# A change to a kernel

A Trainium2 kernel in Tile for eight cores. Each change is traced through the code before it is run; then its result is given, and at the end why.

## The inputs

From the reference program:

~~~python
kernel_name = 'mk_conv_preact_d1_conv_nchw768_r2_e411df'
_drawn_inputs = setup_float32
def setup_float32(seed: int=0):
    np.random.seed(seed)
    _w = jnp.asarray
    def _rec_inputs():
        import jax
        import jax.numpy as jnp
        _gk = jax.random.key(0)
        x = -0.0002221 + 1 * jax.random.normal(jax.random.fold_in(_gk, 1), (32, 384, 32, 32), jnp.float32)
        return x
    x = _rec_inputs()
    def _L0_conv_setup():
        import jax, jax.numpy as jnp
        import numpy as np
        DIM = 384
        HEADS = 12
        B, C, H, W = (32, DIM, 32, 32)
        key = jax.random.key(0)
        k1, k2, k3, k4 = jax.random.split(key, 4)
        x = jax.random.normal(k1, (B, C, H, W), dtype=jnp.float32)
        scale = 1.0 / np.sqrt(DIM)
        qkv_w = jax.random.normal(k2, (DIM, DIM), dtype=jnp.float32) * scale
        temp = jnp.ones((HEADS, 1), dtype=jnp.float32)
        out_w = jax.random.normal(k3, (DIM, DIM), dtype=jnp.float32) * scale
        out_b = jax.random.normal(k4, (DIM,), dtype=jnp.float32) * 0.01
        return {'x': x, 'qkv_w': qkv_w, 'temp': temp, 'out_w': out_w, 'out_b': out_b}
    _L0_conv_all = _L0_conv_setup()
    _L0_conv_in = {k: v for k, v in _L0_conv_all.items() if k in ('qkv_w', 'temp', 'out_w', 'out_b')}
    del _L0_conv_all
    return {'x': x, 'L0_conv_qkv_w': _L0_conv_in['qkv_w'], 'L0_conv_temp': _L0_conv_in['temp'], 'L0_conv_out_w': _L0_conv_in['out_w'], 'L0_conv_out_b': _L0_conv_in['out_b']}
def setup_float32(seed=0):
    import zlib
    import numpy as np
    out = dict(_drawn_inputs(seed))
    spreads = {'L0_conv_temp': (1.0, 0.6)}
    factors = {'L0_conv_out_b': 6.263}
    for name, (base, spread) in spreads.items():
        noise = np.random.default_rng([zlib.crc32(name.encode()), seed]).standard_normal(out[name].shape)
        drawn = base * np.exp(spread * noise) if base else spread * noise
        out[name] = jnp.asarray(drawn.astype(out[name].dtype))
    for name, factor in factors.items():
        out[name] = (out[name] * factor).astype(out[name].dtype)
    return out
def setup_inputs():
    return {k: jnp.asarray(v).astype(jnp.bfloat16) for k, v in setup_float32(0).items()}
~~~

## The kernel

This version passes the check below.

~~~python
from contextlib import ExitStack
from concourse import mybir
from concourse.libnrt import PhysicalAddress, get_dma_mask_from_physical, logical_to_physical_core_id
BF = mybir.dt.bfloat16
F32 = mybir.dt.float32
I32 = mybir.dt.int32
ET = mybir.EngineType
ALU = mybir.AluOpType
ACTF = mybir.ActivationFunctionType
AX = mybir.AxisListType
NB = 4
NLAND = 2
NWARM = 11
NPRE = 2
PIECES = [[[(0, 1), (1, 3)], [(0, 2), (2, 3)]]] * 2 + [[[(0, 3)], [(0, 2), (2, 3)]]] * (NB - 3) + [[[(0, 3)], [(0, 3)]]]
SEM = {}
for _b in range(NB):
    for _u in range(2):
        for _k, _ in PIECES[_b][_u]:
            for _s in range(7):
                SEM[_b, _s, _u, _k] = len(SEM)
FREE = len(SEM)
def input_shard_spec():
    return {"x": (("core_a", "core_b", "hbm"), None, None, None)}
def _route(src, dst, node):
    return PhysicalAddress.from_phys(dst, node_id=node), get_dma_mask_from_physical(src, dst)
def kernel(tc, ins, outs):
    nc = tc.nc
    V, A, T, P = nc.vector, nc.scalar, nc.tensor, nc.gpsimd
    out = outs[0]
    o4 = out.rearrange("b (p k) (u v) w -> b u p k (v w)", k=3, u=2)
    x = ins["x"].rearrange("b (p k) h w -> b p k (h w)", k=3)
    with ExitStack() as es:
        cp = es.enter_context(tc.sbuf_pool(name="const", bufs=1))
        sb = es.enter_context(tc.sbuf_pool(name="sb", bufs=2))
        s1 = es.enter_context(tc.sbuf_pool(name="s1", bufs=1))
        ps = es.enter_context(tc.psum_pool(name="ps", bufs=1))
        def big(tag="e"):
            return ps.tile([128, 512], F32, tag=tag, name=tag, bufs=3)
        def small(shape, dt):
            return ps.tile(shape, dt, tag="sm", name="sm", bufs=2)
        xt = [cp.tile([128, 3, 1024], BF, name=f"x{b}") for b in range(NB)]
        land = [[cp.tile([128, 2, 1536], BF, name=f"land{r}_{s}") for s in range(7)] for r in range(NLAND)]
        qn = cp.tile([128, 3, 384], BF, name="qn")
        on = cp.tile([128, 3, 384], BF, name="on")
        tb = cp.tile([128, 12], BF, name="tb")
        bb = cp.tile([128, 3], BF, name="bb")
        for k in range(3):
            for u in range(2):
                nc.sync.dma_start(out=xt[0][:, k, u * 512:u * 512 + 512], in_=x[0, :, k, u * 512:u * 512 + 512])
        nc.sync.dma_start(out=qn[:], in_=ins["L0_conv_qkv_w"].rearrange("(j p) c -> p j c", p=128))
        nc.sync.dma_start(out=on[:], in_=ins["L0_conv_out_w"].rearrange("(p k) c -> p k c", k=3))
        nc.sync.dma_start(out=tb[:], in_=ins["L0_conv_temp"].rearrange("h o -> (h o)").partition_broadcast(128))
        nc.sync.dma_start(out=bb[:], in_=ins["L0_conv_out_b"].rearrange("(p k) -> p k", k=3))
        for b in range(1, NB):
            nc.sync.dma_start(out=xt[b][:], in_=x[b])
        ident = cp.tile([128, 128], BF, name="ident")
        G = cp.tile([128, 128], F32, name="G")
        Gd = cp.tile([128, 128], F32, name="Gd")
        Ga = cp.tile([128, 128], F32, name="Ga")
        msk = cp.tile([128, 3, 12], F32, name="msk")
        msk2 = cp.tile([128, 2, 12], F32, name="msk2")
        E = cp.tile([128, 384], BF, name="E")
        ones = cp.tile([128, 128], BF, name="ones")
        wrm = cp.tile([128, 512], BF, name="wrm")
        eps5 = cp.tile([128, 2], F32, name="eps5")
        eps8 = cp.tile([128, 24], F32, name="eps8")
        zero = cp.tile([1, 128], BF, name="zero")
        mhalf = cp.tile([128, 1], F32, name="mhalf")
        scr = cp.tile([128, 1], F32, name="scr")
        piTs = [cp.tile([128, 1024], BF, name=f"piT{i}") for i in range(2)]
        V.memset(wrm[:].bitcast(F32), 0.5)
        V.memset(scr[:], 1.0)
        V.memset(eps5[:, 0:1], 0.0)
        V.memset(eps5[:, 1:2], 1e-5)
        V.memset(eps8[:], 1e-8)
        V.memset(mhalf[:], -0.5)
        V.memset(ones[:], 1.0)
        V.memset(zero[:], 0.0)
        for t in piTs:
            V.memset(t[:].bitcast(F32), 0.0)
        ND = 2176.0 / 3072.0
        def band(t, pattern, mult, width):
            P.affine_select(out=t, in_=t, compare_op=ALU.is_ge, fill=0.0, base=0, pattern=pattern, channel_multiplier=mult)
            P.affine_select(out=t, in_=t, compare_op=ALU.is_ge, fill=0.0, base=width - 1,
                            pattern=[[-s, n] for s, n in pattern], channel_multiplier=-mult)
        P.memset(ident[:], 1.0)
        band(ident[:], [[-1, 128]], 1, 1)
        P.memset(G[:], 0.25)
        band(G[:].rearrange("p (g f) -> p g f", f=4), [[-4, 32], [0, 4]], 1, 4)
        P.tensor_scalar(out=Gd[:], in0=G[:], scalar1=ND, scalar2=None, op0=ALU.mult)
        P.tensor_scalar(out=Ga[:], in0=G[:], scalar1=1.0 / 3072.0, scalar2=None, op0=ALU.mult)
        P.memset(msk[:], 1.0)
        band(msk[:], [[128, 3], [-32, 12]], 1, 32)
        def late_consts():
            P.memset(msk2[:], 1.0)
            band(msk2[:].rearrange("p a (j h) -> p (a j) h", h=4), [[0, 6], [-32, 4]], 1, 32)
            P.memset(E[:], 1.0)
            band(E[:], [[1, 384]], -32, 32)
        bias = cp.tile([128, 3], F32, name="bias")
        maskt = cp.tile([128, 3, 12], F32, name="maskt")
        w1T = cp.tile([128, 3, 384], BF, name="w1T")
        w2T = cp.tile([128, 3, 3, 128], BF, name="w2T")
        cc = es.enter_context(tc.collective(replica_groups=[list(range(8))],
                                            shared_outs=[t[:] for lr in land for t in lr],
                                            sems=FREE + NB - NLAND))
        def warm(n, rhs=None):
            if n:
                pd = big()
                for _ in range(n):
                    T.matmul(pd[:], lhsT=wrm[:, :128], rhs=wrm[:] if rhs is None else rhs, start=True, stop=True)
        def bn(b, st, pieces, lo, hi):
            for n in range(lo, hi):
                k, a, e = pieces[n]
                V.bn_stats(out=st[:, n], in_=xt[b][:, k, a:e])
        FULL = [(k, u * 512, u * 512 + 512) for k in range(3) for u in range(2)]
        PART = [(0, 0, 512), (1, 0, 512), (1, 512, 640), (2, 0, 512), (2, 512, 1024)]
        def fold(b, st, pg):
            mv = sb.tile([128, 2], F32, name="mv")
            nm = sb.tile([128, 1], F32, name="nm")
            ve = sb.tile([128, 1], F32, name="ve")
            rs = sb.tile([128, 1], F32, name="rs")
            mh = sb.tile([128, 2], BF, name="mh")
            gs = sb.tile([128, 2], F32, name="gs")
            wp = sb.tile([128, 3, 384], BF, name="wp")
            def aggr():
                V.bn_aggr(out=mv[:], in_=st[:, 0:6 if b else 5])
            def ex2():
                V.scalar_tensor_tensor(out=mv[:, 1:2], in0=mv[:, 0:1], scalar=mv[:, 0:1], in1=mv[:, 1:2],
                                       op0=ALU.mult, op1=ALU.add)
            def group():
                if b:
                    T.matmul(pg[:], lhsT=G[:], rhs=eps5[:], start=True, stop=False)
                T.matmul(pg[:], lhsT=(G if b else Gd)[:], rhs=mv[:], start=False, stop=True)
            def evac():
                V.tensor_scalar(out=nm[:], in0=pg[:, 0:1], scalar1=pg[:, 0:1], scalar2=-1.0, op0=ALU.mult, op1=ALU.mult)
            def msq():
                V.tensor_copy(gs[:], pg[:])
            def var():
                V.tensor_scalar(out=ve[:], in0=nm[:], scalar1=pg[:, 1:2], scalar2=1e-5, op0=ALU.add, op1=ALU.max)
                P.tensor_tensor(out=rs[:], in0=ve[:], in1=mhalf[:], op=ALU.pow)
            def mhi():
                V.tensor_copy(mh[:, 0:1], gs[:, 0:1])
            def mlo():
                V.tensor_tensor(out=mh[:, 1:2], in0=gs[:, 0:1], in1=mh[:, 0:1], op=ALU.subtract)
            def scale():
                for k in range(3):
                    V.tensor_scalar(out=wp[:, k], in0=w1T[:, k], scalar1=rs[:], scalar2=None, op0=ALU.mult)
            return (wp, mh), [aggr, ex2, group, evac, msq, var, mhi, mlo, scale]
        def stats0():
            xb = xt[0]
            pg = small([128, 2], F32)
            st = sb.tile([128, 6, 6], F32, name="st")
            sa = sb.tile([128, 2, 2], F32, name="sa")
            ja = s1.tile([128, 512], BF, name="ja")
            for n, (k, a, e) in enumerate([(0, 512, 1024), (1, 640, 1024)]):
                A.activation(out=ja[:, :e - a], in_=xb[:, k, a:e], func=ACTF.Identity, accum_out=sa[:, n, 0:1])
                A.activation(out=ja[:, :e - a], in_=xb[:, k, a:e], func=ACTF.Square, accum_out=sa[:, n, 1:2])
            T.matmul(pg[:], lhsT=G[:], rhs=eps5[:], start=True, stop=False)
            for n in range(2):
                T.matmul(pg[:], lhsT=Ga[:], rhs=sa[:, n], start=False, stop=False)
            def w1tr(k):
                pt = big("em"[k % 2])[:].bitcast(BF)
                for j in range(3):
                    T.transpose(pt[:, j * 128:(j + 1) * 128], qn[:, j, k:384:3], ident[:])
                A.copy(w1T[:, k], pt[:, :384])
            w1tr(0)
            bn(0, st, PART, 0, 5)
            res, steps = fold(0, st, pg)
            for f in steps[:3]:
                f()
            w1tr(1)
            w1tr(2)
            for f in steps[3:7]:
                f()
            late_consts()
            V.tensor_copy(bias[:], bb[:])
            V.tensor_copy(maskt[:, 0], tb[:])
            steps[7]()
            for j in (2, 1, 0):
                V.tensor_tensor(out=maskt[:, j], in0=msk[:, j], in1=maskt[:, 0], op=ALU.mult)
            steps[8]()
            for j in range(3):
                pt = big("em"[j % 2])[:].bitcast(BF)
                for k in range(3):
                    T.transpose(pt[:, k * 128:(k + 1) * 128], on[:, k, j * 128:(j + 1) * 128], ident[:])
                A.mul(w2T[:, j].rearrange("p k m -> p (k m)"), pt[:, :384], -1.0)
            warm(NPRE)
            return res
        def sample(b, wp, mh, fill, more):
            xb = xt[b]
            if more:
                st1 = sb.tile([128, 6, 6], F32, name="st")
            nbn = iter(range(6))
            def stat(n=1):
                for _ in range(n if more else 0):
                    i = next(nbn)
                    bn(b + 1, st1, FULL, i, i + 1)
            w = sb.tile([128, 3, 1024], BF, name="w")
            wq = sb.tile([128, 3, 1024], BF, name="wq")
            wqT = sb.tile([128, 3, 8, 128], BF, name="wqT")
            nrm = sb.tile([128, 3, 2], F32, name="nrm")
            inv = sb.tile([128, 3], F32, name="inv")
            Bm = sb.tile([128, 3, 12], BF, name="Bm")
            nb = sb.tile([128, 3], F32, name="nb")
            pws, pts = {}, {}
            half = [slice(0, 512), slice(512, 1024)]
            def mm(j, u, ks=(0, 1, 2)):
                if 0 in ks:
                    pws[j, u] = big("em"[u])
                pw = pws[j, u]
                for k in ks:
                    T.matmul(pw[:], lhsT=wp[:, k, j * 128:(j + 1) * 128], rhs=xb[:, k, half[u]], start=(k == 0), stop=(k == 2))
            def sq(j, u):
                A.activation(out=wq[:, j, half[u]], in_=pws[j, u][:], func=ACTF.Square, bias=nb[:, j:j + 1],
                             accum_out=nrm[:, j, u:u + 1])
            def cpw(j, u, eng):
                if eng is V:
                    V.tensor_scalar(out=w[:, j, half[u]], in0=pws[j, u][:], scalar1=nb[:, j:j + 1], scalar2=None, op0=ALU.add)
                else:
                    A.activation(out=w[:, j, half[u]], in_=pws[j, u][:], func=ACTF.Identity, bias=nb[:, j:j + 1])
            def nadd(js):
                V.tensor_tensor(out=inv[:, js], in0=nrm[:, js, 0], in1=nrm[:, js, 1], op=ALU.add)
            def nmax(js):
                V.tensor_scalar(out=inv[:, js], in0=inv[:, js], scalar1=1e-24, scalar2=None, op0=ALU.max)
            def nboth(j):
                V.tensor_scalar(out=inv[:, j:j + 1], in0=nrm[:, j, 0:1], scalar1=nrm[:, j, 1:2], scalar2=1e-24,
                                op0=ALU.add, op1=ALU.max)
            def nrec(js):
                V.reciprocal(inv[:, js], inv[:, js])
            def nmask(js):
                n = js.stop - js.start
                V.tensor_tensor(out=Bm[:, js], in0=maskt[:, js], in1=inv[:, js].unsqueeze(2).to_broadcast([128, n, 12]),
                                op=ALU.mult)
            def tr(j):
                pt = pts[j] = big("eme"[j])[:].bitcast(BF)
                for t in range(8):
                    T.transpose(pt[:, t * 128:(t + 1) * 128], wq[:, j, t * 128:(t + 1) * 128], ident[:])
            def trc(j, eng):
                o = wqT[:, j].rearrange("p t m -> p (t m)")
                if eng is A:
                    A.copy(o, pts[j][:])
                else:
                    V.tensor_copy(o, pts[j][:])
            mm(0, 0, (0, 1))
            pb = small([128, 3, 2], F32)
            for j in range(3):
                for k in range(3):
                    T.matmul(pb[:, j], lhsT=wp[:, k, j * 128:(j + 1) * 128], rhs=mh[:], start=(k == 0), stop=(k == 2))
            mm(0, 0, (2,))
            V.tensor_reduce(out=nb[:], in_=pb[:], axis=AX.X, op=ALU.add, negate=True)
            for j, u in ((0, 1), (1, 0), (1, 1), (2, 0), (2, 1)):
                mm(j, u)
            for j in range(3):
                for u in range(2):
                    sq(j, u)
            js01, js2 = slice(0, 2), slice(2, 3)
            stat(2 if b else 1)
            cpw(0, 0, V)
            if b:
                stat()
            cpw(0, 1, V)
            cpw(1, 0, V)
            nadd(js01)
            nmax(js01)
            nrec(js01)
            nmask(js01)
            nboth(2)
            nrec(js2)
            nmask(js2)
            cpw(1, 1, A)
            tr(0)
            cpw(2, 0, A)
            pss = small([128, 8, 12], F32)
            T.matmul(pss[:].rearrange("p t h -> p (t h)"), lhsT=zero[:], rhs=zero[:, :96], start=True, stop=False)
            for j in range(3):
                for t in range(8):
                    T.matmul(pss[:, t], lhsT=wq[:, j, t * 128:(t + 1) * 128], rhs=Bm[:, j], start=False,
                             stop=(j == 2 and t == 7))
            tr(1)
            tr(2)
            trc(0, V)
            if b < 2:
                warm(2)
            mx = sb.tile([128, 8], F32, name="mx")
            V.tensor_reduce(out=mx[:], in_=pss[:], axis=AX.X, op=ALU.max)
            sc = sb.tile([128, 8, 12], F32, name="sc")
            V.tensor_tensor(out=sc[:], in0=pss[:], in1=mx[:].unsqueeze(2).to_broadcast([128, 8, 12]), op=ALU.subtract)
            A.activation(out=sc[:], in_=sc[:], func=ACTF.Exp)
            if b:
                stat()
            trc(1, A)
            if b:
                trc(2, A)
            fill(False)
            cpw(2, 1, A)
            fill(True)
            pd = small([128, 2, 12], F32)
            T.matmul(pd[:].rearrange("p a h -> p (a h)"), lhsT=G[:], rhs=eps8[:], start=True, stop=False)
            se = sb.tile([128, 8], F32, name="se")
            V.tensor_reduce(out=se[:], in_=sc[:], axis=AX.X, op=ALU.add)
            V.reciprocal(se[:], se[:])
            pi = sb.tile([128, 8, 12], BF, name="pi")
            V.tensor_tensor(out=pi[:], in0=sc[:], in1=se[:].unsqueeze(2).to_broadcast([128, 8, 12]), op=ALU.mult)
            piT = piTs[b % 2]
            ptp = small([12, 1024], BF)
            for t in range(8):
                T.transpose(ptp[:, t * 128:(t + 1) * 128], pi[:, t], ident[:])
            if b:
                stat()
            else:
                trc(2, V)
            V.tensor_copy(piT[0:12, :512], ptp[:, :512])
            A.copy(piT[0:12, 512:], ptp[:, 512:])
            stat()
            y = sb.tile([128, 3, 1024], BF, name="y")
            ot = sb.tile([128, 2, 3, 512], BF, name="ot")
            pps, pos, pbs = {}, {}, {}
            pooled = b > 0 and more
            def expand(u, j):
                pps[u, j] = big()
                T.matmul(pps[u, j][:], lhsT=E[:, j * 128:(j + 1) * 128], rhs=piT[:, half[u]], start=True, stop=True)
            def resid(u, k):
                pos[u, k] = big("m")
                if u == 0 or not pooled:
                    T.matmul(pos[u, k][:], lhsT=ident[:], rhs=xb[:, k, half[u]], start=True, stop=False)
            def pe(u, j):
                pbs[u, j] = sb.tile([128, 512], BF, tag="pb", name="pb", bufs=4)
                if b:
                    A.mul(pbs[u, j][:], pps[u, j][:], na[:, j:j + 1])
                else:
                    A.copy(pbs[u, j][:], pps[u, j][:])
            def ym(u, j):
                V.tensor_tensor(out=y[:, j, half[u]], in0=w[:, j, half[u]], in1=pbs[u, j][:], op=ALU.mult)
            def yd(u, j):
                V.scalar_tensor_tensor(out=y[:, j, half[u]], in0=pps[u, j][:], scalar=na[:, j:j + 1], in1=w[:, j, half[u]],
                                       op0=ALU.mult, op1=ALU.mult)
            def mm2(u, k, js):
                if u == 1:
                    resid(1, k)
                for j in js:
                    T.matmul(pos[u, k][:], lhsT=ow[:, j, k], rhs=y[:, j, half[u]],
                             start=(pooled and u == 1 and j == js[0]), stop=(j == js[-1]))
            def ev(u, k):
                if u == 1 and pooled:
                    tmp = sb.tile([128, 512], BF, tag="tmp", name="tmp", bufs=3)
                    A.activation(out=tmp[:], in_=pos[u, k][:], func=ACTF.Identity, bias=bias[:, k:k + 1])
                    P.tensor_tensor(out=ot[:, u, k], in0=tmp[:], in1=xb[:, k, half[u]], op=ALU.add)
                else:
                    A.activation(out=ot[:, u, k], in_=pos[u, k][:], func=ACTF.Identity, bias=bias[:, k:k + 1])
            for t in range(8):
                T.matmul(pd[:], lhsT=ones[:], rhs=pi[:, t].unsqueeze(1).to_broadcast([128, 2, 12]), start=False, stop=False)
            for j in range(3):
                if b == 0 and j == 1:
                    expand(0, 0)
                for t in range(8):
                    T.matmul(pd[:, 0, 4 * j:4 * j + 4], lhsT=wqT[:, j, t], rhs=pi[:, t, 4 * j:4 * j + 4],
                             start=False, stop=(j == 2 and t == 7))
            for j in range(0 if b else 1, 3):
                expand(0, j)
            for k in range(3):
                resid(0, k)
            dm = sb.tile([128, 2, 3, 4], F32, name="dm")
            ds = sb.tile([128, 2, 3], F32, name="ds")
            na = sb.tile([128, 3], F32, name="na")
            res = steps = None
            if more:
                res, steps = fold(b + 1, st1, small([128, 2], F32))
            def step(i):
                if more:
                    steps[i]()
            V.tensor_tensor(out=dm[:].rearrange("p a j h -> p a (j h)"), in0=pd[:], in1=msk2[:], op=ALU.mult)
            if b:
                step(0)
            V.tensor_reduce(out=ds[:], in_=dm[:], axis=AX.X, op=ALU.add)
            if b:
                step(1)
            else:
                for j in range(3):
                    pe(0, j)
                ym(0, 0)
            V.reciprocal(na[:], ds[:, 0])
            V.tensor_tensor(out=na[:], in0=ds[:, 1], in1=na[:], op=ALU.mult)
            if b == 0:
                ow = s1.tile([128, 3, 3, 128], BF, name="ow")
                def fw(j):
                    V.tensor_scalar(out=ow[:, j], in0=w2T[:, j], scalar1=na[:, j:j + 1], scalar2=None, op0=ALU.mult)
                fw(0)
                fw(1)
                ym(0, 1)
                ym(0, 2)
                A.mul(ow[:, 2], w2T[:, 2], na[:, 2:3])
                expand(1, 0)
                for j in range(3):
                    T.matmul(pos[0, 0][:], lhsT=ow[:, j, 0], rhs=y[:, j, half[0]], start=False, stop=(j == 2))
                    if j < 2:
                        expand(1, j + 1)
                stat()
                pe(1, 0)
                ev(0, 0)
                pe(1, 1)
                pe(1, 2)
                ym(1, 0)
                stat()
                ym(1, 1)
                ym(1, 2)
                stat(2)
                step(0)
                step(1)
                for k in (1, 2):
                    mm2(0, k, (0, 1, 2))
                    ev(0, k)
                exchange(0, ot, PIECES[0][:1])
                mm2(1, 0, (0, 1, 2))
                mm2(1, 1, (0, 1, 2))
                step(2)
                mm2(1, 2, (0, 1, 2))
                warm(2)
                for k in range(3):
                    ev(1, k)
                for i in range(3, 9):
                    step(i)
                exchange(0, ot, [[], PIECES[0][1]])
                return ot, None, res
            ow = w2T
            js = (1, 0, 2)
            yd(0, 1)
            for j in (0, 2):
                pe(0, j)
            step(2)
            step(3)
            ym(0, 0)
            step(4)
            ym(0, 2)
            step(5)
            expand(1, 1)
            for n, j in enumerate(js):
                T.matmul(pos[0, 0][:], lhsT=ow[:, j, 0], rhs=y[:, j, half[0]], start=False, stop=(j == js[-1]))
                if n < 2:
                    expand(1, (0, 2)[n])
            pe(1, 0)
            pe(1, 2)
            ev(0, 0)
            yd(1, 1)
            step(6)
            ym(1, 0)
            step(7)
            ym(1, 2)
            step(8)
            for k in (1, 2):
                mm2(0, k, js)
                ev(0, k)
            exchange(b, ot, PIECES[b][:1])
            for k in range(2):
                mm2(1, k, js)
                ev(1, k)
            def rest(evac):
                if evac:
                    ev(1, 2)
                    exchange(b, ot, [[], PIECES[b][1][1:] if more else PIECES[b][1]])
                else:
                    mm2(1, 2, js)
            if more:
                exchange(b, ot, [[], PIECES[b][1][:1]])
            else:
                rest(False)
                rest(True)
            return ot, rest, res
        def exchange(b, ot, halves):
            lr = land[b % NLAND]
            parts = [(u, k0, k1) for u, hs in enumerate(halves) for k0, k1 in hs]
            for arm in tc.SwitchCoreId([ET.Pool, ET.SP]):
                me = arm.logical % 8
                base = arm.logical - me
                def own(u, k0, k1):
                    nc.sync.dma_start(out=o4[b, u, :, k0:k1], in_=ot[:, u, k0:k1])
                def got(s, u, k0, k1):
                    src = logical_to_physical_core_id(base + 1 + s, arm.node_id_4)
                    n = bin(get_dma_mask_from_physical(src, arm.pa.phys)).count("1")
                    piece = lr[s][:, u, k0 * 512:k1 * 512]
                    for p0, p1 in PIECES[b][u]:
                        if k0 <= p0 and p1 <= k1:
                            cc.wait_inc(cc.sems[SEM[b, s, u, p0]], n, acquire=[piece])
                    nc.sync.dma_start(out=o4[4 * (s + 1) + b, u, :, k0:k1],
                                      in_=piece.rearrange("p (k f) -> p k f", f=512))
                if me == 0:
                    if b == 0 and parts[0][0] == 0:
                        cc.wait_entry_barrier(synchronizes=[])
                        own(0, 0, 1)
                        got(0, 0, 0, 1)
                        own(0, 1, 2)
                        own(0, 2, 3)
                        got(0, 0, 1, 3)
                        for s in range(1, 7):
                            got(s, 0, 0, 1)
                    elif b == 0:
                        own(1, 0, 3)
                        got(0, 1, 0, 3)
                        for u, k0, k1 in [(0, 1, 3)] + parts:
                            for s in range(1, 7):
                                got(s, u, k0, k1)
                    else:
                        for p in parts:
                            own(*p)
                        for p in parts:
                            got(0, *p)
                        for p in parts:
                            for s in range(1, 7):
                                got(s, *p)
                        if parts[-1] == (1, 2, 3) and b - 1 + NLAND < NB:
                            for s in range(7):
                                dst = logical_to_physical_core_id(base + 1 + s, arm.node_id_4)
                                pa, mask = _route(arm.pa.phys, dst, arm.node_id_4)
                                cc.remote_sem_update(cc.sems[FREE + b - 1], pid=pa.pnc, routing_id=pa.rid,
                                                     dma_engine_mask=mask & -mask, release=[land[(b - 1) % NLAND][s][:]])
                else:
                    dst = logical_to_physical_core_id(base, arm.node_id_4)
                    pa, mask = _route(arm.pa.phys, dst, arm.node_id_4)
                    if b >= NLAND and parts[0][0] == 0:
                        cc.wait_inc(cc.sems[FREE + b - NLAND], 1, acquire=[], block_collective=True)
                    for u, k0, k1 in parts:
                        cc.remote_dma(lr[me - 1][:, u, k0 * 512:k1 * 512], ot[:, u, k0:k1].rearrange("p k f -> p (k f)"),
                                      remote_sem=cc.sems[SEM[b, me - 1, u, k0]], pid=pa.pnc,
                                      routing_id=pa.rid, dma_engine_mask=mask)
        with tc.manual_schedule(engines={ET.PE, ET.Activation, ET.DVE, ET.Pool}):
            A.activation(out=scr[:], in_=scr[:], func=ACTF.Exp)
            warm(NWARM)
            nxt = stats0()
            fill = lambda evac: None
            for b in range(NB):
                ot, rest, nxt = sample(b, *nxt, fill, b + 1 < NB)
                fill = rest or (lambda evac: None)
~~~

## The check

Each version is built for the chip and then run in the instruction-level simulator with its race detector on. The run must end, and the outputs must be finite and agree with the reference within bounds. A version can fail by a data race, a semaphore race, a deadlock, NaN or inf, wrong values, a read of memory that it has not written, or a refusal by the build. The simulator fills memory that was never written with NaN and refuses most reads of bytes that still belong to an earlier tile. Tile gives a tile its slot at its first write; tiles of one tag take their slots in the order in which the code first writes them, while other ready work may be reordered; a deadlock over slots is found when the kernel is built. The race detector takes semaphore waits and drains, with what follows from them, as order. Queue order serves between TensorE's matmuls and transposes, except in the row-tile case below; on another engine it does not order a compute instruction's write after an earlier compute instruction's read, whatever the distance. It also counts as data races, when nothing orders them, two engines on one PSUM bank and 32-partition quadrant, reads included; two matmuls from different row tiles of one tiling mode into one bank and quadrant; and two Pool instructions in which different Q7 cores both read or both write the same 16 partitions, the cores being counted from each operand's start partition. A wait on an engine's compute instruction covers its earlier compute instructions. Most reads of SBUF or PSUM bytes last written under another tensor's name are refused, padding included.

## Change 1, to the kernel above

~~~diff
--- before.py
+++ after.py
@@ -14,12 +14,16 @@
 NPRE = 2
 PIECES = [[[(0, 1), (1, 3)], [(0, 2), (2, 3)]]] * 2 + [[[(0, 3)], [(0, 2), (2, 3)]]] * (NB - 3) + [[[(0, 3)], [(0, 3)]]]
 SEM = {}
+FREE = 0
 for _b in range(NB):
     for _u in range(2):
         for _k, _ in PIECES[_b][_u]:
             for _s in range(7):
-                SEM[_b, _s, _u, _k] = len(SEM)
-FREE = len(SEM)
+                if (_b - NLAND, _s, _u, _k) in SEM:
+                    SEM[_b, _s, _u, _k] = SEM[_b - NLAND, _s, _u, _k]
+                else:
+                    SEM[_b, _s, _u, _k] = FREE
+                    FREE += 1
 def input_shard_spec():
     return {"x": (("core_a", "core_b", "hbm"), None, None, None)}
 def _route(src, dst, node):
@@ -145,11 +149,12 @@
                 V.tensor_tensor(out=mh[:, 1:2], in0=gs[:, 0:1], in1=mh[:, 0:1], op=ALU.subtract)
             def scale():
                 for k in range(3):
-                    V.tensor_scalar(out=wp[:, k], in0=w1T[:, k], scalar1=rs[:], scalar2=None, op0=ALU.mult)
+                    (P if b == 1 else V).tensor_scalar(out=wp[:, k], in0=w1T[:, k], scalar1=rs[:], scalar2=None, op0=ALU.mult)
             return (wp, mh), [aggr, ex2, group, evac, msq, var, mhi, mlo, scale]
         def stats0():
             xb = xt[0]
             pg = small([128, 2], F32)
+            late_consts()
             st = sb.tile([128, 6, 6], F32, name="st")
             sa = sb.tile([128, 2, 2], F32, name="sa")
             ja = s1.tile([128, 512], BF, name="ja")
@@ -173,7 +178,6 @@
             w1tr(2)
             for f in steps[3:7]:
                 f()
-            late_consts()
             V.tensor_copy(bias[:], bb[:])
             V.tensor_copy(maskt[:, 0], tb[:])
             steps[7]()
@@ -215,8 +219,8 @@
                 A.activation(out=wq[:, j, half[u]], in_=pws[j, u][:], func=ACTF.Square, bias=nb[:, j:j + 1],
                              accum_out=nrm[:, j, u:u + 1])
             def cpw(j, u, eng):
-                if eng is V:
-                    V.tensor_scalar(out=w[:, j, half[u]], in0=pws[j, u][:], scalar1=nb[:, j:j + 1], scalar2=None, op0=ALU.add)
+                if eng is not A:
+                    eng.tensor_scalar(out=w[:, j, half[u]], in0=pws[j, u][:], scalar1=nb[:, j:j + 1], scalar2=None, op0=ALU.add)
                 else:
                     A.activation(out=w[:, j, half[u]], in_=pws[j, u][:], func=ACTF.Identity, bias=nb[:, j:j + 1])
             def nadd(js):
@@ -255,43 +259,66 @@
                 for u in range(2):
                     sq(j, u)
             js01, js2 = slice(0, 2), slice(2, 3)
-            stat(2 if b else 1)
-            cpw(0, 0, V)
-            if b:
+            pss = small([128, 8, 12], F32)
+            res = steps = None
+            def step(i):
+                if more:
+                    steps[i]()
+            if b:
+                stat(2)
+                cpw(0, 0, V)
                 stat()
-            cpw(0, 1, V)
-            cpw(1, 0, V)
+                cpw(0, 1, V)
+                cpw(1, 0, V)
+            else:
+                res, steps = fold(1, st1, small([128, 2], F32))
+                stat(4)
+                cpw(0, 0, V)
+                stat()
             nadd(js01)
             nmax(js01)
             nrec(js01)
             nmask(js01)
+            if b == 0:
+                stat()
             nboth(2)
+            if b == 0:
+                step(0)
             nrec(js2)
             nmask(js2)
-            cpw(1, 1, A)
             tr(0)
+            if b:
+                cpw(1, 1, A)
+            else:
+                step(1)
+                cpw(0, 1, A)
+                cpw(1, 0, A)
             cpw(2, 0, A)
-            pss = small([128, 8, 12], F32)
             T.matmul(pss[:].rearrange("p t h -> p (t h)"), lhsT=zero[:], rhs=zero[:, :96], start=True, stop=False)
             for j in range(3):
                 for t in range(8):
                     T.matmul(pss[:, t], lhsT=wq[:, j, t * 128:(t + 1) * 128], rhs=Bm[:, j], start=False,
                              stop=(j == 2 and t == 7))
+            if b == 0:
+                step(2)
             tr(1)
             tr(2)
-            trc(0, V)
+            if b:
+                trc(0, V)
             if b < 2:
                 warm(2)
             mx = sb.tile([128, 8], F32, name="mx")
             V.tensor_reduce(out=mx[:], in_=pss[:], axis=AX.X, op=ALU.max)
             sc = sb.tile([128, 8, 12], F32, name="sc")
             V.tensor_tensor(out=sc[:], in0=pss[:], in1=mx[:].unsqueeze(2).to_broadcast([128, 8, 12]), op=ALU.subtract)
+            if b == 0:
+                for i in (3, 4, 5):
+                    step(i)
             A.activation(out=sc[:], in_=sc[:], func=ACTF.Exp)
             if b:
                 stat()
             trc(1, A)
-            if b:
-                trc(2, A)
+            trc(2, A)
             fill(False)
             cpw(2, 1, A)
             fill(True)
@@ -299,7 +326,11 @@
             T.matmul(pd[:].rearrange("p a h -> p (a h)"), lhsT=G[:], rhs=eps8[:], start=True, stop=False)
             se = sb.tile([128, 8], F32, name="se")
             V.tensor_reduce(out=se[:], in_=sc[:], axis=AX.X, op=ALU.add)
+            if b == 0:
+                step(6)
             V.reciprocal(se[:], se[:])
+            if b == 0:
+                step(7)
             pi = sb.tile([128, 8, 12], BF, name="pi")
             V.tensor_tensor(out=pi[:], in0=sc[:], in1=se[:].unsqueeze(2).to_broadcast([128, 8, 12]), op=ALU.mult)
             piT = piTs[b % 2]
@@ -309,14 +340,19 @@
             if b:
                 stat()
             else:
-                trc(2, V)
+                trc(0, V)
             V.tensor_copy(piT[0:12, :512], ptp[:, :512])
-            A.copy(piT[0:12, 512:], ptp[:, 512:])
-            stat()
+            if b:
+                A.copy(piT[0:12, 512:], ptp[:, 512:])
+                stat()
+            else:
+                V.tensor_copy(piT[0:12, 512:], ptp[:, 512:])
+                cpw(1, 1, V)
+                step(8)
             y = sb.tile([128, 3, 1024], BF, name="y")
             ot = sb.tile([128, 2, 3, 512], BF, name="ot")
             pps, pos, pbs = {}, {}, {}
-            pooled = b > 0 and more
+            pooled = more
             def expand(u, j):
                 pps[u, j] = big()
                 T.matmul(pps[u, j][:], lhsT=E[:, j * 128:(j + 1) * 128], rhs=piT[:, half[u]], start=True, stop=True)
@@ -351,7 +387,7 @@
             for t in range(8):
                 T.matmul(pd[:], lhsT=ones[:], rhs=pi[:, t].unsqueeze(1).to_broadcast([128, 2, 12]), start=False, stop=False)
             for j in range(3):
-                if b == 0 and j == 1:
+                if b == 0 and j == 2:
                     expand(0, 0)
                 for t in range(8):
                     T.matmul(pd[:, 0, 4 * j:4 * j + 4], lhsT=wqT[:, j, t], rhs=pi[:, t, 4 * j:4 * j + 4],
@@ -360,15 +396,13 @@
                 expand(0, j)
             for k in range(3):
                 resid(0, k)
+                if b == 0 and k < 2:
+                    expand(1, k)
             dm = sb.tile([128, 2, 3, 4], F32, name="dm")
             ds = sb.tile([128, 2, 3], F32, name="ds")
             na = sb.tile([128, 3], F32, name="na")
-            res = steps = None
-            if more:
+            if b and more:
                 res, steps = fold(b + 1, st1, small([128, 2], F32))
-            def step(i):
-                if more:
-                    steps[i]()
             V.tensor_tensor(out=dm[:].rearrange("p a j h -> p a (j h)"), in0=pd[:], in1=msk2[:], op=ALU.mult)
             if b:
                 step(0)
@@ -383,73 +417,64 @@
             V.tensor_tensor(out=na[:], in0=ds[:, 1], in1=na[:], op=ALU.mult)
             if b == 0:
                 ow = s1.tile([128, 3, 3, 128], BF, name="ow")
-                def fw(j):
-                    V.tensor_scalar(out=ow[:, j], in0=w2T[:, j], scalar1=na[:, j:j + 1], scalar2=None, op0=ALU.mult)
-                fw(0)
-                fw(1)
+                def fw(j, ks, eng):
+                    if eng is A:
+                        A.mul(ow[:, j, ks], w2T[:, j, ks], na[:, j:j + 1])
+                    else:
+                        V.tensor_scalar(out=ow[:, j, ks], in0=w2T[:, j, ks], scalar1=na[:, j:j + 1], scalar2=None, op0=ALU.mult)
+                k0, k12 = slice(0, 1), slice(1, 3)
+                js = (0, 1, 2)
                 ym(0, 1)
+                fw(0, k0, V)
+                fw(1, k0, V)
+                fw(2, k0, A)
                 ym(0, 2)
-                A.mul(ow[:, 2], w2T[:, 2], na[:, 2:3])
-                expand(1, 0)
-                for j in range(3):
+                for j in js:
                     T.matmul(pos[0, 0][:], lhsT=ow[:, j, 0], rhs=y[:, j, half[0]], start=False, stop=(j == 2))
-                    if j < 2:
-                        expand(1, j + 1)
-                stat()
+                    if j == 0:
+                        expand(1, 2)
+                fw(2, k12, A)
+                fw(0, k12, V)
+                fw(1, k12, V)
                 pe(1, 0)
+                V.tensor_tensor(out=y[:, 2, half[1]], in0=pps[1, 2][:], in1=w[:, 2, half[1]], op=ALU.mult)
                 ev(0, 0)
+                mm2(0, 1, js)
                 pe(1, 1)
+                ym(1, 0)
+                ym(1, 1)
+                ev(0, 1)
+                mm2(0, 2, js)
+                ev(0, 2)
+            else:
+                ow = w2T
+                js = (1, 0, 2)
+                yd(0, 1)
+                for j in (0, 2):
+                    pe(0, j)
+                step(2)
+                step(3)
+                ym(0, 0)
+                step(4)
+                ym(0, 2)
+                step(5)
+                expand(1, 1)
+                for n, j in enumerate(js):
+                    T.matmul(pos[0, 0][:], lhsT=ow[:, j, 0], rhs=y[:, j, half[0]], start=False, stop=(j == js[-1]))
+                    if n < 2:
+                        expand(1, (0, 2)[n])
+                pe(1, 0)
                 pe(1, 2)
+                ev(0, 0)
+                yd(1, 1)
+                step(6)
                 ym(1, 0)
-                stat()
-                ym(1, 1)
+                step(7)
                 ym(1, 2)
-                stat(2)
-                step(0)
-                step(1)
+                step(8)
                 for k in (1, 2):
-                    mm2(0, k, (0, 1, 2))
+                    mm2(0, k, js)
                     ev(0, k)
-                exchange(0, ot, PIECES[0][:1])
-                mm2(1, 0, (0, 1, 2))
-                mm2(1, 1, (0, 1, 2))
-                step(2)
-                mm2(1, 2, (0, 1, 2))
-                warm(2)
-                for k in range(3):
-                    ev(1, k)
-                for i in range(3, 9):
-                    step(i)
-                exchange(0, ot, [[], PIECES[0][1]])
-                return ot, None, res
-            ow = w2T
-            js = (1, 0, 2)
-            yd(0, 1)
-            for j in (0, 2):
-                pe(0, j)
-            step(2)
-            step(3)
-            ym(0, 0)
-            step(4)
-            ym(0, 2)
-            step(5)
-            expand(1, 1)
-            for n, j in enumerate(js):
-                T.matmul(pos[0, 0][:], lhsT=ow[:, j, 0], rhs=y[:, j, half[0]], start=False, stop=(j == js[-1]))
-                if n < 2:
-                    expand(1, (0, 2)[n])
-            pe(1, 0)
-            pe(1, 2)
-            ev(0, 0)
-            yd(1, 1)
-            step(6)
-            ym(1, 0)
-            step(7)
-            ym(1, 2)
-            step(8)
-            for k in (1, 2):
-                mm2(0, k, js)
-                ev(0, k)
             exchange(b, ot, PIECES[b][:1])
             for k in range(2):
                 mm2(1, k, js)
@@ -484,6 +509,7 @@
                     nc.sync.dma_start(out=o4[4 * (s + 1) + b, u, :, k0:k1],
                                       in_=piece.rearrange("p (k f) -> p k f", f=512))
                 if me == 0:
+                    six = range(1, 7)
                     if b == 0 and parts[0][0] == 0:
                         cc.wait_entry_barrier(synchronizes=[])
                         own(0, 0, 1)
@@ -491,21 +517,21 @@
                         own(0, 1, 2)
                         own(0, 2, 3)
                         got(0, 0, 1, 3)
-                        for s in range(1, 7):
+                        for s in six:
                             got(s, 0, 0, 1)
-                    elif b == 0:
-                        own(1, 0, 3)
-                        got(0, 1, 0, 3)
-                        for u, k0, k1 in [(0, 1, 3)] + parts:
-                            for s in range(1, 7):
-                                got(s, u, k0, k1)
+                    elif parts == [(1, 0, 2)] and b == 0:
+                        own(1, 0, 2)
+                        for s in six:
+                            got(s, 0, 1, 3)
+                        for s in range(7):
+                            got(s, 1, 0, 2)
                     else:
                         for p in parts:
                             own(*p)
                         for p in parts:
                             got(0, *p)
                         for p in parts:
-                            for s in range(1, 7):
+                            for s in six:
                                 got(s, *p)
                         if parts[-1] == (1, 2, 3) and b - 1 + NLAND < NB:
                             for s in range(7):
~~~

### Trace

1. The hunks, in order:
 - `SEM`/`FREE`: pieces of sample b reuse the numbers of b-2.
 - `scale`: `wp` is written on Pool for fold(1).
 - `late_consts()` moves to the start of `stats0`.
 - `cpw` takes any engine.
 - In sample 0, stat, fold(1), its steps, the `w` copies and the `wqT` copies are re-placed; `pss` is named earlier.
 - The `piT` copies of sample 0 go to V.
 - `pooled = more` now includes b=0.
 - Expands, `fw`, `ym`, `ev` of b=0 are re-ordered, and b=0 joins the common tail with `rest`.
 - Receiver: the `elif b == 0` branch becomes `elif parts == [(1, 0, 2)] and b == 0`.

2. Semaphore numbers. b=0 has pieces (u,k) = (0,0),(0,1),(1,0),(1,2), 7 each: 0..27. b=1 gives 28..55. b=2 has keys (0,0),(1,0),(1,2), all present at b=0. b=3 has (0,0),(1,0), present at b=1. So `FREE` is 56, with FREE+0=56 and FREE+1=57; `sems=FREE + NB - NLAND` is 58. The largest data number is SEM[1,6,1,2] = 55.

3. Can an increment of b=2 meet a wait of b=0? A sender at b=2 first does `cc.wait_inc(cc.sems[FREE + b - NLAND], 1, ..., block_collective=True)` on 56. The receiver posts 56 in the exchange of b=1 with parts (1,2,3), `release=[land[0][s][:]]`, so after the output DMAs that read land[0], each of which follows its wait. All b=0 pieces are received by then: (0,0) and (0,1) for s=0 and (0,0) for six in call one; (0,1) for six and (1,0) for seven in call two; (1,2) in call three. The pair b=1/b=3 uses 57 likewise. Reuse on core 0 closes.

4. PSUM tag "sm" in sample 0, first-write order: pg0, pb, pss (the zero matmul), pg1 (step 2, after the pss matmuls), pd, ptp. With two slots, pss needs pg0 done (`var` of fold 0), pg1 needs pb done (`nb` reduce), pd needs pss done (the `sc` subtract), and ptp needs pg1 done (step 5, written before `se`). No wait points forward on an engine queue.

5. PSUM tag "e" in sample 0: pws00, pws10, pws20, tr0, tr2, warm, expand(0,0), (0,1), (0,2), (1,0), (1,1), (1,2). tr0 needs cpw(0,0,V). tr2 needs cpw(1,0,A), written earlier. warm needs cpw(2,0,A). expand(0,0) can take the slot of warm, which no reader holds. expand(1,0) needs pe(0,0), a scalar copy that needs only expand(0,0). expand(1,2) needs pe(0,2). No cycle.

6. Tag "m": pws01, pws11, pws21, tr1, pos00, pos01, pos02. tr1 needs cpw(0,1,A); pos00 needs trc(1,A). pos01 needs cpw(1,1,V), which on V follows the piT copies, whose transposes precede resid on PE. pos02 needs cpw(2,1,A). pos10 and pos11 need ev(0,0) and ev(0,1). In sample 1, pos12 follows pws01, pws11, pws21 and tr1 and takes the slot of pws11, freed by `cpw(1,1,A)`. Closed.

7. Data in sample 0. Stats: 4+1+1 = 6 of `st1` before step(0). `w` gets (0,0) V, (0,1) A, (1,0) A, (2,0) A, (2,1) A, (1,1) V: all six. `ow` gets k=0 and k=1:3 for every j before mm2(0,1). With `pooled`, resid(1,k) adds no identity matmul, `start` falls on j=js[0], and `ev` adds xb on Pool: the residual is counted once. "pb": the fifth tile, pe(1,1), takes pe(0,0)'s slot after ym(0,0).

8. Operands. `cpw` is called only with V or A, so Pool never reads PSUM. `scale` on Pool has `wp`, `w1T` and `rs` in SBUF. The y product takes one PSUM input, pps[1,2], within the one-PSUM-input rule of the Trainium skill's PSUM page. msk2 and E are written before use, earlier than they used to be.

9. Receiver at b=0 by hand. Call one has parts[0][0]=0: first branch. Call two has parts [(1,0,2)]: new elif. Call three, from `rest(True)` in sample 1, has parts `PIECES[0][1][1:]` = [(1,2,3)]: the else branch. Its tail is `if parts[-1] == (1, 2, 3) and b - 1 + NLAND < NB`. With b=0 that is (1,2,3) and -1+2 = 1 < 4: true. Before the change no b=0 call came here, since `elif b == 0` took the second one.

10. What is sent then: `cc.remote_sem_update(cc.sems[FREE + b - 1], ...)`, number 55, to cores 1..7, with `release=[land[(b - 1) % NLAND][s][:]]`, that is land[1]. Number 55 is SEM[1,6,1,2], which core 0 waits on for piece (1,2) of core 7. On cores 1..7 does anything wait on 55? The sender branch waits only on 56 and 57. So seven cores each receive an increment that no wait ever takes.

11. Does it corrupt data? 55 on core 0 is a separate core's semaphore, so its count stays right; 56 and 57 are posted at b=1 and b=2. Senders of b=1 do not wait on a FREE number, and nothing is released early. Values and progress are untouched.

12. Does it break semaphore order? Before, every remote increment was met by a wait: data on core 0, `FREE` and `FREE + 1` on the senders. Now the increment of 55 on each sender is ordered with nothing on that core: the later wait on 56 is for another remote update, and the Trainium skill's DMA page says that completion is what orders, not the queue. Any end-of-collective clear or balance of `cc.sems` would be unordered with this increment. No printed line shows such a clear or balance.

13. Weighing. Slots, data and reuse on core 0 close; the b=2 reuse is closed by the wait on 56. The one fault is certain to execute: a stray update of number 55 to seven cores at b=0, taken by no wait. Its likeliest form is a semaphore race, an increment not ordered with a clear. Since the printed lines show no wait on 55 at those cores, a harmless leftover stays possible.

Verdict before the run: it fails with a semaphore race (chance of passing: 35 in 100).

### Result

The version failed with a semaphore race.

~~~text
concourse.bass_interp.WorkerRaceCondition: Worker process crashed during simulation: 4 (exit code 1), 5 (exit code 1), 6 (exit code 1), 7 (exit code 1), 8 (exit code 1)
Worker 4 raised bass_rust.SemaphoreRace: Pool (I-122754) clears semaphore 156:collective_55_88 from 9 to 0 but is not ordered after these increments of it, which may then land after it:
core 0 (I-5071) (incremented it to 9)
(The other workers' errors are in this exception's `raised`, and on stderr.)
~~~

## Trying a fix

Steps 9, 10 and 12 found it. collective_55 is number `FREE + b - 1` at b=0: core 0 posts it from I-5071, no sender waits, and Pool's clear in worker 4 is unordered with it. The posting must require b above 0; no printed line explains the other eight counts.

~~~diff
--- before.py
+++ after.py
@@ -534,5 +534,5 @@
                             for s in six:
                                 got(s, *p)
-                        if parts[-1] == (1, 2, 3) and b - 1 + NLAND < NB:
+                        if b and parts[-1] == (1, 2, 3) and b - 1 + NLAND < NB:
                             for s in range(7):
                                 dst = logical_to_physical_core_id(base + 1 + s, arm.node_id_4)
~~~

With `b` required, core 0 posts only 56 at b=1 and 57 at b=2, and each is met by the blocking wait of the sample that reuses the landing tiles. The third b=0 call still stores its own piece and the seven received ones. No count or space total changes. The remaining risk is a fault behind this one, in the reused data numbers or in sample 0's values; the order and the arithmetic recounted there close. Chance of passing: 90 in 100.

The patched version passed the check.

The run confirms that the one added condition removes the race; the patched version was not run on a chip. The patch cures the fault: the stray update is no longer sent, while 56 and 57 are posted as before. It gives up no overlap and no part of the change. The third b=0 call could instead have been kept out of the final `else` by its own branch. The pass proves no other hunk alone.

## Why change 1 failed

The rule comes from the message: a semaphore's clear must be ordered after the increments made before it. Before the change, `elif b == 0` kept every b=0 call after the first away from the final `else`, so `FREE + b - 1` was computed only at b=1 and 2. Those two updates are met by the senders' blocking waits. At the end of the kernel every announced count is waited for, but the senders announce none for this update of 55, so nothing orders it before the clear. The other eight counts in the message would fit the join after the arms: it pads a slot on every core up to the largest total that an arm announces, and the arm of core 0 announces `n` on 55 at b=1. The value of `n` is not printed.

On a chip nothing printed shows wrong values, as no data uses slot 55 on those cores.

The trace in hindsight. Steps 9 and 10 decided it and hold. The trace's verdict, a semaphore race, was right.

Step 6 is false in "pos01 needs cpw(1,1,V)". With three slots pos00 gets the slot of tr1 (`trc(1,A)`), and pos01 can take that of pws21 (`cpw(2,1,A)`), which stands before pe(0,0) on the scalar queue. Its "pos02 needs cpw(2,1,A)" is false too: it needs `cpw(1,1,V)`. No cycle follows from the right mapping.

Step 12 rested on a clear that no printed line shows; the message settles that doubt, since a clear exists and is unordered. The trace named no second fault, and the patched version shows none.

To carry over. When a change narrows an `elif` that used to absorb a case, run each call of that case into the final branch and compute every semaphore index it posts. An index such as `FREE + b - 1` at b=0 needs an announced wait on the core that receives it, or some other order that puts the increment before the clear.
